# A change to a kernel

A Trainium2 kernel in raw Bass. Each change is traced through the code before it is run; then its result is given, and at the end why.

## The inputs

From the reference program:

~~~python
kernel_name = 'mk_adaln_d2_jaxref_r4_72da56'
~~~

The reference program's inputs, by name, type and shape:

~~~text
L0_attn_x: float32 [8, 1024, 256]
L0_attn_ln_gamma: float32 [256]
L0_attn_ln_beta: float32 [256]
L0_attn_light_qkv_w: float32 [256, 1536]
L0_attn_light_out_w: float32 [512, 256]
L0_attn_q_route_tok: float32 [256]
L0_attn_kv_route_tok: float32 [256]
L0_attn_heavy_gamma: float32 [256]
L0_attn_heavy_q_w: float32 [256, 512]
L0_attn_heavy_kv_w: float32 [8, 128, 256]
L0_attn_heavy_null_kv: float32 [2, 8, 64]
L0_attn_heavy_out_w: float32 [512, 256]
L0_attn_null_q_token: float32 [256]
L0_ffn_Win: float32 [256, 64]
L0_ffn_bin_: float32 [64]
L0_ffn_W1: float32 [64, 16]
L0_ffn_b1: float32 [64, 16]
L0_ffn_W2: float32 [64, 16]
L0_ffn_b2: float32 [64]
L0_ffn_Wout: float32 [64, 256]
L0_ffn_bout: float32 [256]
L0_c: float32 [8, 256]
L0_wmod: float32 [256, 1536]
L1_attn_Wq: float32 [256, 256]
L1_attn_Wk: float32 [256, 256]
L1_attn_Wv: float32 [256, 256]
L1_attn_q_gamma: float32 [16]
L1_attn_q_beta: float32 [16]
L1_attn_k_gamma: float32 [16]
L1_attn_k_beta: float32 [16]
L1_attn_Wo: float32 [256, 256]
L1_attn_bo: float32 [256]
L1_ffn_w1: float32 [1024, 256]
L1_ffn_b1: float32 [1024]
L1_ffn_w2: float32 [256, 1024]
L1_ffn_b2: float32 [256]
L1_c: float32 [8, 256]
L1_wmod: float32 [256, 1536]
~~~

## The kernel

This version passes the check below. Parts that the changes do not touch are left out, as marked.

~~~python
from contextlib import ExitStack
import math
import numpy as np
import concourse.bass as bass
from concourse import mybir
F32 = mybir.dt.float32
BF16 = mybir.dt.bfloat16
F32R = mybir.dt.float32r
I32 = mybir.dt.int32
U32 = mybir.dt.uint32
ALU = mybir.AluOpType
ACT = mybir.ActivationFunctionType
AX_X = mybir.AxisListType.X
P = 128
B, N, D = 8, 1024, 256
T = N // P
KD = D // P
H0, DH = 8, 64
HD = H0 * DH
WIN = 64
NPAD = N + 2 * WIN
NQ = 256
NITER, EPS, EPS0, DECAY = 20, 0.03, 4.0, 0.7
EFF_K = min(NQ * 9.0 / 8.0, N)
H1, HD1 = 16, 16
G1 = 4
NG = H1 // G1
KS = 6 * HD1
KA = KS + 2
F1 = 1024
FT = F1 // P
NH, TH = N // 2, T // 2
ZONE_B = 13648
ARENA = 22864
MU, INNER = 64, 16
NEG = -1e30
LOG_K = math.log(max(EFF_K, 1e-20))
FLOOR_EXP = 87.4
C_LNG, C_LNB, C_HG, C_BIN, C_W1, C_B1, C_W2, C_B2, C_FB1 = 0, 2, 4, 6, 7, 15, 23, 31, 32
NCOLS = 40
R_NULL, R_BOUT, R_BO, R_B2 = (i * D for i in range(4))
R_GB = 4 * D
NROWS = R_GB + 4 * HD1
UNITS = TH * H0 // 2
def at(base, start, shape, dt=F32):
    n = int(np.prod(shape))
    v = base[:, start:start + (n if dt != BF16 else n // 2)]
    if dt != F32:
        v = v.bitcast(dt)
    names = " ".join(f"x{i}" for i in range(len(shape)))
    return v.rearrange(f"p ({names}) -> p {names}", **{f"x{i}": s for i, s in enumerate(shape)})
def zone(base, start):
    pos = [start]
    def view(shape, dt=F32):
        v = at(base, pos[0], shape, dt)
        pos[0] += int(np.prod(shape)) // (2 if dt == BF16 else 1)
        assert pos[0] <= ARENA
        return v
    return view
STEPS = {
    "begin": 1, "start": 1, ("light", 0): 17 + 2 * (UNITS + 6), ("light", 1): 12 + 2 * (UNITS + 6),
    ("att", 0): 10 + 6 + 1 + 16 + 2 + 6, ("att", 1): 26 + 10 + 1 + 32 + 2 + 6,
    "hrows": 16, "heavy": 58, "chain": 42, ("mlp1", 0): 24, ("mlp1", 1): 24, "hnorm": 10,
}
PACE = {('light', 0): (1.88, 0.9), ('light', 1): (1.0, 1.1), ('att', 0): (1.79, 0.9, 0.72), ('att', 1): (1.0, 1.15, 0.72)}
FIRST = {('light', 0): (3.01, 0.54), ('light', 1): (1.2, 1.1)}
CHAIN_AHEAD = (12, 2)
HROWS_BEHIND_MLP, HEAVY_BEHIND_HROWS, HEAVY_BEHIND_ATT, HNORM_BEHIND_ATT, ATT_BEHIND_MLP, MLP_BEHIND_LIGHT = (9, 12, 15, 46, 14, 2)
LOAD_STEP = 8
LAG = 14
def steps_of(key):
    return STEPS[key[0] if key[0] in STEPS else (key[0], key[2])]
def pace_of(key, n, pace):
    if key[0] == "light":
        return (PACE if key[1] else FIRST)[key[0], key[2]][n >= (17, 12)[key[2]]]
    if key[0] == "att":
        f = len(first_fills(key[2])) + 1
        return PACE[key[0], key[2]][(n >= f) + (n >= f + NG * TH * (key[2] + 1))]
    return pace
def schedule():
    lanes, gate = [[], [], []], {}
    for b in range(B):
        lanes[0] += [("begin", b, 0), ("start", b, 0), ("light", b, 0), ("light", b, 1), ("att", b, 0), ("att", b, 1)]
        lanes[1] += [("hrows", b, 0), ("heavy", b, 0)] * (b == 0) + [("chain", b, 0), ("chain", b, 2), ("mlp1", b, 0)]
        lanes[1] += [("heavy", b + 1, 0)] * (b + 1 < B) + [("mlp1", b, 1)]
        lanes[2] += [("chain", b, 1), ("chain", b, 3)] + [("hrows", b + 1, 0), ("hnorm", b + 1, 0)] * (b + 1 < B)
        if b:
            gate["start", b, 0] = [(("hnorm", b, 0), 10)]
            gate["hrows", b, 0] = [(("mlp1", b - 1, 0), HROWS_BEHIND_MLP)]
            gate["heavy", b, 0] = [(("hrows", b, 0), HEAVY_BEHIND_HROWS), (("att", b - 1, 1), HEAVY_BEHIND_ATT)]
            gate["hnorm", b, 0] = [(("att", b - 1, 1), HNORM_BEHIND_ATT)]
        for q in range(4):
            light = ("light", b, q // 2)
            gate["chain", b, q] = [(("heavy", b, 0), steps_of(("heavy", b, 0))), (light, steps_of(light) - CHAIN_AHEAD[q % 2])]
            if b:
                gate["chain", b, q].append((("mlp1", b - 1, 1), 24))
        gate["att", b, 0] = [(("chain", b, 0), 42), (("chain", b, 1), 42)]
        gate["att", b, 1] = [(("chain", b, 2), 42), (("chain", b, 3), 42), (("mlp1", b, 0), ATT_BEHIND_MLP)]
        gate["mlp1", b, 0] = [(("att", b, 0), steps_of(("att", b, 0)) - 2), (("chain", b, 3), 42)]
        gate["mlp1", b, 1] = [(("att", b, 1), steps_of(("att", b, 1)))] + [(("light", b + 1, 0), MLP_BEHIND_LIGHT)] * (b + 1 < B)
    gate["hrows", 0, 0] = [(("begin", 0, 0), 1)]
    order, done, lag, credit, pace = [], {}, {}, 0.0, 1.0
    def reached(wants):
        return all(done.get(key, 0) >= n for key, n in wants)
    def turn(lane):
        key = lanes[lane][0]
        n = done.get(key, 0)
        if n == 0 and not reached(gate.get(key, [])):
            return
        if (key[0] == "hnorm" or key[0] == "chain" and key[1] == 0 and key[2] < 2) and lag.setdefault(key, LAG) > 0:
            lag[key] -= 1
            return
        if key[0] == "chain" and key[2] == 3 and n == 41 and not reached([(("chain", key[1], 2), 42), (("att", key[1], 0), 22)]):
            return
        if key[0] == "mlp1" and key[2] == 0 and n == 1 and not reached([(("att", key[1], 0), steps_of(("att", key[1], 0)))]):
            return
        if key[0] == "light" and key[1] > 0 and key[2] == 0 and n == LOAD_STEP and not reached([(("heavy", key[1], 0), steps_of(("heavy", key[1], 0)))]):
            return
        order.append(key)
        done[key] = n + 1
        if n + 1 == steps_of(key):
            lanes[lane].pop(0)
    while any(lanes):
        if lanes[0]:
            pace = pace_of(lanes[0][0], done.get(lanes[0][0], 0), pace)
            credit += pace
        while credit >= 1.0 and lanes[0]:
            turn(0)
            credit -= 1.0
        for lane in range(1, 3):
            if lanes[lane]:
                turn(lane)
    return order
def take(stages):
    live, left = {}, {}
    for key in ORDER:
        if key[0] not in stages:
            continue
        if key not in live:
            live[key], left[key] = stages[key[0]](key[1], key[2]), steps_of(key)
        next(live[key])
        left[key] -= 1
        if left[key] == 0:
            assert next(live[key], None) is None, key
def qkv_uses(c):
    out = [("q", m, c * NH + WIN, (c + 1) * NH + WIN) for m in range(4)]
    for m in range(4):
        out.append(("k", m, c * NH + P, (c + 1) * NH + P))
        if c == 0:
            out.append(("k", m, 0, P))
    return out + [("v", j, 0, 0) for j in range(c, TH + 1)]
def on_act(n):
    return (n + 1) % 2 == 1
def qkv_counts(c):
    uses = qkv_uses(c)
    return (sum(k == "q" or on_act(n) for n, (k, *_) in enumerate(uses)), sum(k == "q" or not on_act(n) for n, (k, *_) in enumerate(uses)))
QKV_A, QKV_V = ([qkv_counts(c)[i] for c in range(2)] for i in range(2))
QKV_T = [len(qkv_uses(c)) for c in range(2)]
SLOT_LOADS = [sum((NG * c + g) % 3 == s for c in range(2) for g in range(NG)) for s in range(3)]
def slot(c, g):
    return (NG * c + g) % 3
def group_loaded(b, c, g):
    before = sum(slot(*divmod(i, NG)) == slot(c, g) for i in range(NG * c + g + 1))
    return 32 * (SLOT_LOADS[slot(c, g)] * b + before)
def att_base(b, c, g):
    return b * NG * 3 * TH + c * NG * TH + g * TH * (c + 1)
CHAIN_T = ("m_n2", "win", "wfo", "p_n2", "qk0", "qk1", "v", "sp0", "sp1")
CHAIN_V = ("hadd", "m_st", "m_ag", "m_ep", "m_no") + tuple(f"g{j}" for j in range(INNER // 2 + 1)) + (
    "xa", "p_st", "p_ag", "p_ep", "p_no", "v1", "hs", "ta0", "ta1", "ad0", "rs0", "r0", "ad1", "rs1", "r1", "rr0", "rr1")
CHAIN_A = ("m_ev", "s") + tuple(f"l{j}" for j in range(INNER // 2)) + ("p_ev", "qc0", "qc1", "ln", "rs", "hi0", "mi0", "hi1", "mi1")
CHAIN_P = ("m_pow", "m_bi", "xa", "p_pow", "p_bi", "qq0", "qq1", "ro0", "ro1", "lo0", "lo1")
CHAIN_BANKS = {(0, 0): (5, 6), (0, 1): (7, 6), (1, 0): (6,), (1, 1): (7,)}
SPLIT_DMAS = 10
def chain_bank(c, j, op):
    banks = CHAIN_BANKS[c, j]
    return banks[CHAIN_T.index(op) % len(banks)]
def nth(ops, n, op):
    return len(ops) * n + ops.index(op) + 1
MAX_BANKS = (4, 5)
def fills(c):
    kinds = ["D"] + ["F0", "F1", "F2", "F3"] * c + ["E"]
    return [(kind, h) for kind in kinds for h in range(G1)] + [("O", p) for p in range(G1 // 2)]
def fill_base(b, c, g):
    return NG * (b * (len(fills(0)) + len(fills(1))) + (len(fills(0)) if c else 0)) + g * len(fills(c))
AHEAD = (6, 10)
LAST_FILLS = ((1, 5, 9), (4, 13, 21))
def first_fills(c):
    return [(0, *f) for f in fills(c)] + [(1, *f) for f in fills(c)[:AHEAD[c]]]
def fills_beside(c, step, h):
    first = 0
    for g, last in enumerate(LAST_FILLS[c]):
        if first <= step <= last:
            todo, steps = fills(c)[0 if g else AHEAD[c]:], last - first + 1
            mine = todo[len(todo) * (step - first) // steps:len(todo) * (step - first + 1) // steps]
            return [(g + 1, *f) for j, f in enumerate(mine) if j * G1 // len(mine) == h]
        first = last + 1
    return []
def parts_beside(c, step):
    return LAST_FILLS[c].index(step) + 1 if step in LAST_FILLS[c] else None
def row_beside(c, step):
    return parts_beside(c, step - 1)
ORDER = schedule()
class Semaphores:
    def __init__(self, nc):
        self.nc, self.stack, self.held = nc, ExitStack(), []
    def __call__(self, name):
        self.held.append(self.stack.enter_context(self.nc.semaphore(name)))
        return self.held[-1]
    def close(self):
        nums = range(min(s.num for s in self.held), max(s.num for s in self.held) + 1)
        self.nc.gpsimd.dma_reset(nums)
        self.nc.gpsimd.sem_clear(nums)
        self.nc.all_engine_barrier()
        self.stack.close()
def adaln_kernel(nc, a, out):
    ctx = ExitStack()
    with ctx:
# ... lines 218 to 232 left out
        cols = sb("cols", [P, NCOLS])
# ... lines 234 to 272 left out
        arena = sb("arena", [P, ARENA])
# ... lines 274 to 284 left out
        wmod = at(arena, 0, [2, KD, 6 * D])
        w1r = at(arena, 6144, [FT, D])
        w2r = at(arena, 8192, [KD, F1])
        modr = at(arena, 10240, [12 * D])
        sgn = at(arena, 13312, [FT * D + KD * F1], BF16)
        sg, sc, cT = (at(arena, 15360 + 32 * i, [2, KD, B]) for i in range(3))
        cs = at(arena, 22528, [P])
        tokc = at(arena, 22656, [KD, 2])
# ... lines 293 to 300 left out
        xs = [at(arena, 16384 + T * D * i, [T, D]) for i in range(3)] + [xt[:, :, :], xn[:, :, :]]
# ... lines 302 to 309 left out
        with nc.Block() as block:
            @block.vector
            def _(v):
# ... lines 313 to 345 left out
                def modulate(u):
# ... lines 347 to 349 left out
                    v.tensor_tensor(x, x, mods[u // 4][:, u % 4, 1].unsqueeze(1).broadcast_to([P, T, D]), ALU.mult).then_inc(r_mul, 1)
# ... lines 351 to 389 left out
            def _(s):
# ... lines 391 to 408 left out
                def take_scores(u):
                    if u:
                        s.wait_ge(r_cs, 16 * u)
                    for h in range(2):
                        s.wait_ge(r_dot, 2 * u + h + 1)
                        s.activation(s_row[:, h * NH:(h + 1) * NH], bank[4 + h][0:2, :], ACT.Copy).then_inc(r_row, 1)
# ... lines 415 to 417 left out
                def take_rows(q):
                    s.wait_ge(t_rows, q + 1)
                    s.activation(modr[0:B, q * 512:(q + 1) * 512], bank[7][0:B, :], ACT.Copy).then_inc(a_rows, 1)
# ... lines 421 to 494 left out
            def _(g):
# ... lines 496 to 499 left out
                def shift(u):
                    x = xs[u % XB]
                    g.wait_ge(r_mul, u + 1)
                    g.tensor_tensor(x, x, mods[u // 4][:, u % 4, 0].unsqueeze(1).broadcast_to([P, T, D]), ALU.add).then_inc(r_add, 1)
# ... lines 504 to 511 left out
            def _(sp):
# ... lines 513 to 519 left out
                sp.dma_start(cols[:, :], a["cols"]).then_inc(in_const, 16)
# ... lines 521 to 564 left out
        wtmp = [at(arena, 16384 + F1 * i, [F1]) for i in range(2)]
# ... lines 566 to 568 left out
        group, lower = at(arena, 0, [P]), at(arena, 128, [P])
        iota = at(arena, 256, [NQ])
        tokv = at(arena, 512, [T])
        cu, cex, cw, m1, m2, r1, posm = (at(arena, 1152 + 128 * i, [P]) for i in range(7))
# ... lines 573 to 577 left out
        row, row8 = at(arena, 2048, [P])[0:1, :], at(arena, 2176, [2 * B])[0:1, :]
        zero = at(arena, 2304, [P])
        posT = at(arena, 2432, [2 * B, T])
        val = at(arena, 5120, [2 * B * T, 5], BF16)
        scT, rest = at(arena, 5440, [2 * B * T]), at(arena, 5568, [2 * B * T])
        iotab = at(arena, 5696, [NQ], BF16)
        parts5 = at(arena, 5824, [4 * B, 5])
        off = at(arena, 5984, [4 * B])
        hot = [[at(arena, 3072 + NQ // 2 * (i + T * s), [NQ], BF16) for i in range(T)] for s in range(2)]
# ... lines 587 to 594 left out
        def vector_hnorm(v):
            def hnorm(b, _):
# ... lines 597 to 619 left out
            return hnorm
        def gpsimd_hnorm(g):
            def hnorm(b, _):
# ... lines 623 to 631 left out
            return hnorm
        with nc.Block() as block:
# ... lines 634 to 651 left out
            def _(v):
# ... lines 653 to 687 left out
                def center():
# ... lines 689 to 694 left out
                    for k in range(KD):
                        v.tensor_tensor(v4[:, k], v4[:, k], wm[:, k].unsqueeze(2).broadcast_to([P, 2 * H1, HD1]), ALU.subtract).then_inc(v_wqk, 1)
# ... lines 697 to 738 left out
                give_pe(v.tensor_copy(row.rearrange("o (g t) -> o g t", t=T), row8.unsqueeze(2).broadcast_to([1, 2 * B, T])))
# ... lines 740 to 766 left out
                for shift in list(range(29, 0, -2)) + [0]:
                    nk = 4 if shift else 2
                    settle()
                    step(v.scalar_tensor_tensor(out=candi[:, 0:nk], in0=digit[:, 0:nk], scalar=shift, in1=thri.broadcast_to([P, nk]),
# ... lines 771 to 819 left out
                step(v.tensor_copy(rest.rearrange("p (g t) -> p g t", t=T), tokv.unsqueeze(1).broadcast_to([P, 2 * B, T])))
# ... lines 821 to 846 left out
            def _(g):
                cosr, sinr = rope1[:, 0], rope1[:, 1]
                for i in range(2):
                    gm = rows[:, R_GB + 2 * i * HD1:R_GB + (2 * i + 1) * HD1]
                    bt = rows[:, R_GB + (2 * i + 1) * HD1:R_GB + (2 * i + 2) * HD1]
                    bc = lambda w, m: w.unsqueeze(1).broadcast_to([P, T, m])
# ... lines 853 to 874 left out
            def _(s):
                s.preload_act_table_set("natural_log_exp_and_others")
                for it in range(1, NITER):
# ... lines 878 to 881 left out
                    for n, (m, c0, nn) in enumerate(TURNS):
                        if TURN_STEP[n] + 1 == it:
# ... lines 884 to 886 left out
                            s.activation(dst, bank[6 + n % 2][:, 0:nn * P].rearrange("p (c q) -> p c q", q=P), ACT.Copy).then_inc(b_take, 1)
# ... lines 888 to 958 left out
        view = zone(arena, 0)
# ... lines 960 to 968 left out
        view = zone(arena, 0)
# ... lines 970 to 978 left out
        view = zone(arena, ZONE_B)
# ... lines 980 to 982 left out
        HB = ZONE_B + 4100
        view = zone(arena, HB)
# ... lines 985 to 989 left out
        view = zone(arena, HB)
# ... lines 991 to 994 left out
        nullg = at(arena, ZONE_B + 8960, [D])
        class Lane:
            def __init__(self, j):
                z = ZONE_B + 4608 * j
                view = zone(arena, z)
                self.sT, self.rl, self.gT = view([2 * P]), [view([2 * P]) for _ in range(2)], view([2 * P])
                self.xpair = view([2, D])
                view = zone(arena, z)
# ... lines 1003 to 1010 left out
        lane = [Lane(j) for j in range(2)]
        g1, xn2m = at(arena, ZONE_B, [FT, NH]), at(arena, ZONE_B + FT * NH, [TH, D])
        hT2x = at(arena, HB + 1536, [KD, NH])
        hT2h = nc.alloc_sbuf_tensor_at("hT2h", [P, KD, NH], F32R, offset=xh_at)
        hT2l = nc.alloc_sbuf_tensor_at("hT2l", [P, KD, NH], F32R, offset=arena_at + 4 * (HB + 1536), align_bytes=4)
        xadd2 = [at(arena, HB + 3088 + i * D, [D]) for i in range(2)]
# ... lines 1017 to 1027 left out
        def tri_no(b, c, g, kt_, pr):
            return ((2 * b + c) * NG + g) * 2 * TH + (kt_ - TH * c) * 2 + pr
# ... lines 1030 to 1034 left out
        with nc.Block() as block:
            @block.tensor
            def _(t):
# ... lines 1038 to 1058 left out
                def light(b, c):
# ... lines 1060 to 1095 left out
                    def scores(n):
# ... lines 1097 to 1104 left out
                        left[bk] = [(v_soft, UNITS * H + n + 1)]
                    def turn(n):
                        for w in left[2]:
                            t.wait_ge(*w)
                        t.wait_ge(p_norm0, UNITS * H + n + 1)
# ... lines 1110 to 1112 left out
                        left[2] = [(a_pt if n % 2 else v_pt, (UNITS * H + n) // 2 + 1)]
                    def weigh(n):
# ... lines 1115 to 1119 left out
                        t.wait_ge(a_pt if n % 2 else v_pt, (UNITS * H + n) // 2 + 1)
# ... lines 1121 to 1132 left out
                    for n in range(UNITS + 6):
                        if n < UNITS:
                            scores(n)
                        if 0 <= n - 3 < UNITS:
                            turn(n - 3)
                        yield
                        if 0 <= n - 4 < UNITS:
# ... lines 1140 to 1143 left out
                def heavy(b, _):
# ... lines 1145 to 1253 left out
                def chain(b, q):
                    c, j = divmod(q, 2)
                    n, L, x0 = 2 * b + c, lane[j], TH * c + 2 * j
# ... lines 1257 to 1330 left out
                def att(b, c):
# ... lines 1332 to 1336 left out
                    def fill(g, kind, h, wide=32):
# ... lines 1338 to 1346 left out
                        if kind == "D":
                            for r in range(0, P, wide):
                                t.matmul(bank[bk][r:r + wide], identb[:, r:r + wide], cmask[:, :].unsqueeze(1).broadcast_to([P, TH, P]), start=True, stop=True)
# ... lines 1350 to 1364 left out
                    def row_of(g):
                        G = (2 * b + c) * NG + g
# ... lines 1367 to 1373 left out
                    def score(g, kt_, h):
                        G = (2 * b + c) * NG + g
# ... lines 1376 to 1387 left out
                    def times_v(g, kt_):
# ... lines 1389 to 1402 left out
                        left[3] = [(a_og, (2 * b + c) * NG + g + 1)]
                    def normalize(g):
                        G = (2 * b + c) * NG + g
# ... lines 1406 to 1415 left out
                    for n, f in enumerate(first_fills(c)):
# ... lines 1417 to 1425 left out
                    for g in range(NG):
# ... lines 1427 to 1442 left out
                    normalize(NG - 1)
                    yield
                    for k in range(KD):
# ... lines 1446 to 1448 left out
                        t.wait_ge(v_oc, (2 * b + c + 1) * NG)
# ... lines 1450 to 1464 left out
                def mlp1(b, c):
# ... lines 1466 to 1495 left out
                take({"start": start, "light": light, "heavy": heavy, "chain": chain, "att": att, "mlp1": mlp1})
            @block.vector
            def _(v):
# ... lines 1499 to 1501 left out
                def turn_norm(b, c):
                    H = 2 * b + c
                    v.wait_ge(t_hT, 2 * H + 2)
                    v.tensor_scalar(hT[:, 1, WIN + c * NH:WIN + (c + 1) * NH], bank[2 * c + 1], cols[:, C_LNG + 1:C_LNG + 2], cols[:, C_LNB + 1:C_LNB + 2],
                                    ALU.mult, ALU.add).then_inc(v_hT, 1)
                def light(b, c):
# ... lines 1508 to 1526 left out
                    def soften(n):
                        i, sl = n // (H0 // 2), n % 4
                        mk = wmask[:, 0 if (c, i) == (0, 0) else 2 if (c, i) == (1, TH - 1) else 1]
                        v.wait_ge(t_s0, UNITS * H + n + 1)
                        if H or n >= 2:
                            v.wait_ge(a_exp0, UNITS * H + n - 1)
# ... lines 1533 to 1537 left out
                    def turned(n):
                        if n % 2 == 0:
                            v.wait_ge(t_turn0, UNITS * H + n + 1)
                            if H or n >= 2:
                                v.wait_ge(t_pv0, UNITS * H + n - 1)
                            v.tensor_copy(pt[n % 2].rearrange("p c q -> p (c q)"), bank[2]).then_inc(v_pt, 1)
                    def invert(n):
                        sl = n % 4
                        v.wait_ge(a_exp0, UNITS * H + n + 1)
                        if H or n >= 4:
                            v.wait_ge(p_norm0, UNITS * H + n - 3)
# ... lines 1549 to 1556 left out
                    for n in range(UNITS + 6):
                        if n < UNITS:
                            soften(n)
                        if 0 <= n - 3 < UNITS:
                            turned(n - 3)
                        if 0 <= n - 1 < UNITS:
# ... lines 1563 to 1567 left out
                def hrows(b, _):
# ... lines 1569 to 1588 left out
                def heavy(b, _):
# ... lines 1590 to 1596 left out
                    def rope(j):
# ... lines 1598 to 1600 left out
                        cs_ = lambda lo, hi: ropeg[:, j, lo:hi].unsqueeze(1).broadcast_to([P, H0, hi - lo])
# ... lines 1602 to 1691 left out
                def chain(b, q):
                    c, j = divmod(q, 2)
                    n, L, x0 = 2 * b + c, lane[j], TH * c + 2 * j
# ... lines 1695 to 1723 left out
                    v.tensor_copy(L.gT, cols[:, C_B2:C_B2 + 1].broadcast_to([P, 2 * P])).then_inc(done, 1)
                    yield
                    yield
                    for k in range(INNER // 2):
                        v.wait_ge(a_chain[j], nth(CHAIN_A, n, f"l{k}"))
                        v.wait_ge(done, nth(CHAIN_V, n, f"g{k}"))
                        v.scalar_tensor_tensor(out=L.gT, in0=L.rl[k % 2], scalar=cols[:, C_W2 + k:C_W2 + k + 1], in1=L.gT,
# ... lines 1731 to 1733 left out
                    v.tensor_tensor(L.xpair, bank[chain_bank(c, j, "wfo")].rearrange("p (t d) -> p t d", d=D), gates[:, 1].unsqueeze(1).broadcast_to([P, 2, D]),
# ... lines 1735 to 1753 left out
                    def table(tab, i):
                        return tab[:, i, x0:x0 + 2].unsqueeze(2).broadcast_to([P, 2, H1, HD1])
# ... lines 1756 to 1761 left out
                    def scale(i):
                        v.wait_ge(done, nth(CHAIN_V, n, f"ad{i}"))
                        v.wait_ge(a_chain[j], nth(CHAIN_A, n, "rs"))
                        rs4 = L.hs.rearrange("p (t h) -> p t h", t=2)[:, :, i * H1:(i + 1) * H1].unsqueeze(3).broadcast_to([P, 2, H1, HD1])
# ... lines 1766 to 1789 left out
                def att(b, c):
# ... lines 1791 to 1794 left out
                    def fill(g, kind, h):
                        G = (2 * b + c) * NG + g
# ... lines 1797 to 1813 left out
                    def parts_of(g, taken):
                        G = (2 * b + c) * NG + g
# ... lines 1816 to 1823 left out
                    def row_of(g):
                        G = (2 * b + c) * NG + g
# ... lines 1826 to 1829 left out
                    def normalize(g):
                        G = (2 * b + c) * NG + g
# ... lines 1832 to 1838 left out
                        v.tensor_tensor(oc[:, :, g * G1 * HD1:(g + 1) * G1 * HD1].rearrange("p t (h d) -> p t h d", d=HD1),
                                        ov[:, :, :, 0:HD1], rc.unsqueeze(3).broadcast_to([P, TH, G1, HD1]), ALU.mult).then_inc(v_oc, 1)
# ... lines 1841 to 1847 left out
                    for n, f in enumerate(first_fills(c)):
# ... lines 1849 to 1855 left out
                    for g in range(NG):
# ... lines 1857 to 1869 left out
                    normalize(NG - 1)
# ... lines 1871 to 1881 left out
                def mlp1(b, c):
# ... lines 1883 to 1896 left out
                take({"start": start, "light": light, "hrows": hrows, "heavy": heavy, "chain": chain, "att": att, "mlp1": mlp1,
                      "hnorm": vector_hnorm(v)})
            @block.scalar
            def _(s):
# ... lines 1901 to 1908 left out
                def turn_norm(b, c):
                    H = 2 * b + c
                    s.wait_ge(t_hT, 2 * H + 1)
                    s.activation(hT[:, 0, WIN + c * NH:WIN + (c + 1) * NH], bank[2 * c], ACT.Identity, scale=cols[:, C_LNG:C_LNG + 1],
                                 bias=cols[:, C_LNB:C_LNB + 1]).then_inc(a_hT, 1)
                def light(b, c):
                    H = 2 * b + c
                    tn = sum(QKV_T) * b + (QKV_T[0] if c else 0)
                    for n, (kind, m, lo, hi) in enumerate(qkv_uses(c)):
# ... lines 1918 to 1920 left out
                        if kind == "q":
                            s.wait_ge(t_qkv, tn + n + 1)
                            s.wait_ge(p_zero, 2 * (b + 1))
                            s.activation(qt[0:DH, m, 0, :], bank[bk][0:DH], ACT.Copy, scale=DH ** -0.5).then_inc(a_qkv, 1)
                        elif on_act(n):
# ... lines 1926 to 1928 left out
                            if kind == "k":
                                s.activation(kt[:, m, lo - c * NH:hi - c * NH], bank[bk][:, 0:hi - lo], ACT.Copy).then_inc(a_qkv, 1)
                            else:
                                s.activation(vt[:, m, :, 0:DH], bank[bk].rearrange("p (h d) -> p h d", d=DH), ACT.Copy).then_inc(a_qkv, 1)
                        yield
                    def soften(n):
                        sl = n % 4
                        s.wait_ge(v_soft, UNITS * H + n + 1)
                        if H or n >= 3:
                            s.wait_ge(t_turn0, UNITS * H + n - 2)
                        if H or n >= 4:
                            s.wait_ge(v_rec0, UNITS * H + n - 3)
# ... lines 1941 to 1945 left out
                    def turned(n):
                        if n % 2:
                            s.wait_ge(t_turn0, UNITS * H + n + 1)
                            if H or n >= 2:
                                s.wait_ge(t_pv0, UNITS * H + n - 1)
                            s.activation(pt[n % 2].rearrange("p c q -> p (c q)"), bank[2], ACT.Copy).then_inc(a_pt, 1)
                    def weigh(n):
                        i, p_ = divmod(n, H0 // 2)
                        if p_ == H0 // 2 - 1:
                            s.wait_ge(t_pv0, UNITS * H + n + 1)
                            if H or i:
                                s.wait_ge(t_o0, TH * H + i)
                            s.activation(onT.rearrange("p c q -> p (c q)"), bank[3 + i % 2], ACT.Copy).then_inc(a_on, 1)
                    for n in range(UNITS + 6):
                        if n < UNITS:
                            soften(n)
                        if 0 <= n - 3 < UNITS:
                            turned(n - 3)
                        yield
                        if 0 <= n - 4 < UNITS:
                            weigh(n - 4)
                        yield
                def heavy(b, _):
# ... lines 1969 to 1971 left out
                    for j in range(4):
                        if j % 2:
                            s.wait_ge(t_hx, 4 * b + j + 1)
                            for k in range(KD):
                                ins = s.activation(nT[:, j // 2, k], bank[6 + j // 2][:, k * NQ:(k + 1) * NQ], ACT.Copy, scale=cols[:, C_HG + k:C_HG + k + 1])
                            ins.then_inc(a_nT, 1)
                        yield
                    def turn_qk(j):
# ... lines 1980 to 1982 left out
                        if j < 2:
                            s.wait_ge(v_hset, b + 1)
                            s.activation(qz[0:DH, :, 0, q0:q0 + P], bv[0:DH], ACT.Copy)
                            s.activation(qz[DH:P, :, 1, q0:q0 + P], bv[DH:P], ACT.Copy).then_inc(a_hqkT, 1)
                        else:
                            s.activation(kh[:, :, 1 + q0:1 + q0 + P], bv, ACT.Copy).then_inc(a_hqkT, 1)
                    for j in range(6):
                        yield
                        if 1 <= j < 5:
# ... lines 1992 to 1995 left out
                            s.activation(hqk[:, j - 1], bank[7], ACT.Copy, scale=DH ** -0.5 if j < 3 else 1.0).then_inc(a_hqk, 1)
# ... lines 1997 to 2020 left out
                def norm_half(b, c, banks):
# ... lines 2022 to 2029 left out
                    for k in range(KD):
                        s.wait_ge(v_nx if k else a_nx, H + 1)
                        s.activation(hT2h[:, k], hT2x[:, k], ACT.Copy).then_inc(a_n2, 1)
                    yield
                def chain(b, q):
                    c, j = divmod(q, 2)
                    n, L = 2 * b + c, lane[j]
# ... lines 2037 to 2049 left out
                    s.activation(L.sT, bank[chain_bank(c, j, "win")][:, 0:2 * P], ACT.Identity, bias=cols[:, C_BIN:C_BIN + 1]).then_inc(done, 1)
                    yield
                    s.wait_ge(done, nth(CHAIN_A, n, "s"))
                    for k in range(INNER // 2):
                        if k >= 2:
                            s.wait_ge(v_chain[j], nth(CHAIN_V, n, f"g{k - 1}"))
                        s.activation(L.rl[k % 2], L.sT, ACT.Relu, scale=cols[:, C_W1 + k:C_W1 + k + 1], bias=cols[:, C_B1 + k:C_B1 + k + 1]).then_inc(done, 1)
                        yield
                    for _ in range(8):
                        yield
                    turned("p", 2)
                    yield
                    yield
                    for i in range(2):
                        s.wait_ge(t_chain[j], nth(CHAIN_T, n, f"qk{i}"))
                        s.activation(L.QC[:, i], bank[chain_bank(c, j, f"qk{i}")], ACT.Copy).then_inc(done, 1)
                        yield
                    for _ in range(2):
                        yield
                    s.wait_ge(v_chain[j], nth(CHAIN_V, n, "hs"))
                    exp_tables()
                    s.activation(L.hs, L.hs, ACT.Ln, scale=1.0 / HD1, bias=eps5[:, 0:1]).then_inc(done, 1)
                    yield
                    s.wait_ge(done, nth(CHAIN_A, n, "ln"))
                    s.activation(L.hs, L.hs, ACT.Exp, scale=-0.5).then_inc(done, 1)
                    yield
                    for _ in range(5):
                        yield
                    def high(i):
                        s.wait_ge(t_chain[j], nth(CHAIN_T, n, f"sp{i}"))
                        s.activation(L.parts[0][:, 2 * i:2 * i + 2], bank[chain_bank(c, j, f"sp{i}")].rearrange("p (m n) -> p m n", m=2), ACT.Copy).then_inc(done, 1)
                    def middle(i):
                        s.wait_ge(v_chain[j], nth(CHAIN_V, n, f"rr{i}"))
                        s.activation(L.parts[1][:, 2 * i:2 * i + 2], L.T1.rearrange("p t (m n) -> p (t m) n", n=2 * P)[:, 2 * i:2 * i + 2], ACT.Copy).then_inc(done, 1)
                    if n:
                        s.wait_ge(split_out[1 - c][j], 16 * SPLIT_DMAS * (b + c))
                    high(0)
                    yield
                    middle(0)
                    high(1)
                    yield
                    middle(1)
                    yield
                    yield
                def att(b, c):
                    def score(g, kt_, h):
                        n, pn = score_no(b, c, g, kt_, h), pair_no(b, c, g, kt_, h // 2)
                        q0, w_ = width(c, kt_)
                        s.wait_ge(t_s1, n + 1)
                        if h % 2 == 0 and pn >= 4:
                            s.wait_ge(t_pv1, 2 * (pn - 3))
                        exp_tables()
                        s.activation(pp[pn % 4][:, h % 2, 0:w_], bank[n % 3][:, 0:w_], ACT.Exp).then_inc(a_exp1, 1)
                    def take_out(g):
                        G = (2 * b + c) * NG + g
                        s.wait_ge(t_pv1, score_no(b, c, g, TH * (c + 1) - 1, G1 - 1) + 1)
                        if G >= 2:
                            s.wait_ge(t_og, G - 1)
                        if g < 2:
                            s.wait_ge(t_o1, TH * (2 * b + c))
                        s.activation(og[G % 2], bank[3], ACT.Copy).then_inc(a_og, 1)
                    for _ in first_fills(c):
                        yield
                    yield
                    for g in range(NG):
                        steps = TH * (c + 1)
                        for kt_ in range(steps):
                            for h in range(G1):
                                score(g, kt_, h)
                            if g > 0 and kt_ == 0:
                                take_out(g - 1)
                            yield
                    take_out(NG - 1)
                    yield
                    yield
                    for k in range(KD):
                        s.wait_ge(t_oc, 2 * (2 * b + c) + k + 1)
                        s.wait_ge(t_og, (2 * b + c + 1) * NG)
                        uses = NG * (len(fills(c)) + 2) + k + 1
                        s.activation(ocT[:, k], bank[MAX_BANKS[uses % 2]], ACT.Copy).then_inc(a_oc, 1)
                        yield
                    for i in range(TH):
                        yield
                def mlp1(b, c):
                    H = 2 * b + c
                    banks = MLP1_BANKS[c]
                    yield from norm_half(b, c, banks)
                    if c == 0:
                        s.wait_ge(split_out[1][0], 16 * SPLIT_DMAS * (b + 1))
                    for m in range(FT):
                        s.wait_ge(t_w1, FT * H + m + 1)
                        gelu_tables[0] = True
                        s.activation(g1[:, m], bank[banks[m % len(banks)]], ACT.Gelu, scale=alpha1[:, m:m + 1],
                                     bias=cols[:, C_FB1 + m:C_FB1 + m + 1]).then_inc(a_g, 1)
                        yield
                    for i in range(TH):
                        yield
                        yield
                take({"start": start, "light": light, "heavy": heavy, "chain": chain, "att": att, "mlp1": mlp1})
            @block.gpsimd
            def _(g):
                def start(b, _):
                    if b:
                        g.wait_ge(t_o1, 2 * TH * b)
                    g.memset(hT[:, :, 0:WIN], 0.0)
                    g.memset(hT[:, :, WIN + N:NPAD], 0.0).then_inc(p_zero, 1)
                    g.wait_ge(p_zero, 2 * b + 1)
                    g.memset(qt[0:DH, :, 1], 0.0)
                    g.memset(qt[DH:P, :, 0], 0.0).then_inc(p_zero, 1)
                    g.wait_ge(p_zero, 2 * (b + 1))
                    g.wait_ge(gate2_in, 16 * (b + 1))
                    g.tensor_tensor(gbias[:, 1], rows[:, R_BO:R_BO + D], gates[:, 2], ALU.mult).then_inc(p_bias2, 1)
                    yield
                def light(b, c):
                    H = 2 * b + c
                    if c == 1:
                        g.wait_ge(t_s0, UNITS * H)
                        g.tensor_copy(kt[:, :, 0:P], kt[:, :, NH:NH + P]).then_inc(p_halo, 1)
                        g.wait_ge(t_pv0, UNITS * H)
                        g.tensor_copy(vt[:, 0], vt[:, TH]).then_inc(p_halo, 1)
                    for _ in qkv_uses(c):
                        yield
                    def normalize(n):
                        sl = n % 4
                        g.wait_ge(v_rec0, UNITS * H + n + 1)
                        g.tensor_tensor(pm[n % 3], pm[n % 3], rcl[:, 2 * sl:2 * sl + 2].unsqueeze(2).broadcast_to([P, 2, 2 * P]), ALU.mult).then_inc(p_norm0, 1)
                    def project(i):
                        g.wait_ge(v_o0, TH * H + i + 1)
                        g.wait_ge(x_in[c], 16 * (b + 1))
                        x = xt[:, TH * c + i]
                        g.tensor_tensor(x, x, xadd, ALU.add).then_inc(p_o0, 1)
                    for n in range(UNITS + 6):
                        if 0 <= n - 1 < UNITS:
                            normalize(n - 1)
                        yield
                        if n >= 8 and n % 4 == 0:
                            project(n // 4 - 2)
                        yield
                def hrows(b, _):
                    if b:
                        g.wait_ge(t_n2, 4 * b - 2)
                        g.wait_ge(split_out[1][0], 16 * SPLIT_DMAS * b)
                        g.wait_ge(p_chain[1], nth(CHAIN_P, 2 * b - 1, "lo1"))
                    for j in range(4):
                        g.indirect_dma_start(out=rg[:, j], out_offset=None, in_=h_d,
                                             in_offset=bass.IndirectOffsetOnAxis(ap=idx_all[:, 0, 4 * b + j:4 * b + j + 1], axis=0)).then_inc(g_in[j], 16)
                        yield
                    for j in range(4):
                        g.indirect_dma_start(out=ropeg[:, j], out_offset=None, in_=a["rope0"],
                                             in_offset=bass.IndirectOffsetOnAxis(ap=idx_all[:, 1, 4 * b + j:4 * b + j + 1], axis=0)).then_inc(rope_in[j], 16)
                        yield
                    g.wait_ge(gate01_in, 16 * (b + 1))
                    if b:
                        g.wait_ge(split_out[1][1], 16 * SPLIT_DMAS * b)
                    g.tensor_tensor(nullg, rows[:, R_NULL:R_NULL + D], gates[:, 0], ALU.mult).then_inc(p_const, 1)
                    g.tensor_tensor(gbias[:, 0], rows[:, R_BOUT:R_BOUT + D], gates[:, 1], ALU.mult).then_inc(p_const, 1)
                    yield
                    yield
                    g.wait_ge(v_hrn, b + 1)
                    g.tensor_tensor(rn, rn, mhalf[:, 0:4], ALU.pow).then_inc(p_hrn, 1)
                    for _ in range(6):
                        yield
                def heavy(b, _):
                    if b:
                        g.wait_ge(t_w2, TH * (2 * b - 1))
                    for j in range(4):
                        yield
                    for j in range(6):
                        yield
                        if 1 <= j < 5:
                            x4, r = (w.rearrange("p (h d) -> p h d", d=DH) for w in (hqk[:, j - 1], rt1))
                            g.wait_ge(a_hqk, 4 * b + j)
                            g.wait_ge(rope_in[j - 1], 16 * (b + 1))
                            if j > 1:
                                g.wait_ge(v_hrot, 4 * b + j - 1)
                            g.tensor_tensor(r, x4, ropeg[:, j - 1, 0:DH].unsqueeze(1).broadcast_to([P, H0, DH]), ALU.mult).then_inc(p_hrot, 1)
                        yield
                    def head_normalize(n):
                        sl = n % 4
                        g.wait_ge(v_hrc, 16 * b + n + 1)
                        g.tensor_tensor(ph[n % 6][:, 1:NQ + 1], ph[n % 6][:, 1:NQ + 1], rch[:, sl:sl + 1].broadcast_to([P, NQ]), ALU.mult).then_inc(p_hn, 1)
# ... lines 2231 to 2251 left out
                def add_bias(b, c, bias, gate):
# ... lines 2253 to 2257 left out
                    g.tensor_tensor(x, x, btmp.unsqueeze(1).broadcast_to([P, TH, D]), ALU.add).then_inc(p_bias, 1)
                    g.wait_ge(p_bias, q + 1)
                def chain(b, q):
                    c, j = divmod(q, 2)
                    n, L, x0 = 2 * b + c, lane[j], TH * c + 2 * j
                    x = xt[:, x0:x0 + 2]
                    done = p_chain[j]
                    def statistics(op, bias):
# ... lines 2266 to 2271 left out
                        g.tensor_tensor(x, x, bias.unsqueeze(1).broadcast_to([P, 2, D]), ALU.add).then_inc(done, 1)
# ... lines 2273 to 2295 left out
                    def rotate(i):
                        x4, b4 = (w[:, :, i * D:(i + 1) * D].rearrange("p t (h d) -> p t h d", d=HD1) for w in (L.QC, L.T2))
                        tb = lambda lo, hi: tabB[:, i, x0:x0 + 2, lo:hi].unsqueeze(2).broadcast_to([P, 2, H1, hi - lo])
# ... lines 2299 to 2312 left out
                def att(b, c):
                    for _ in first_fills(c):
                        yield
                    yield
                    for gr in range(NG):
# ... lines 2318 to 2335 left out
                def mlp1(b, c):
# ... lines 2337 to 2348 left out
                take({"start": start, "light": light, "hrows": hrows, "heavy": heavy, "chain": chain, "att": att, "mlp1": mlp1,
                      "hnorm": gpsimd_hnorm(g)})
# ... lines 2351 to 2356 left out
            def _(sp):
# ... lines 2358 to 2361 left out
                def load_group(b, c, g):
# ... lines 2363 to 2366 left out
                    i = NG * c + g
                    if i >= 3:
                        sp.wait_ge(t_pv1, score_no(b, *divmod(i - 3, NG), TH * ((i - 3) // NG + 1) - 1, G1 - 1) + 1)
# ... lines 2370 to 2373 left out
                def put_row(b, c, g):
                    G = (2 * b + c) * NG + g
# ... lines 2376 to 2391 left out
                def hrows(b, _):
# ... lines 2393 to 2401 left out
                    sp.dma_start(heavy_d.rearrange("(t p) d -> p t d", p=P), nullg.unsqueeze(1).broadcast_to([P, T, D])).then_inc(fill_in, 16)
                    for _ in range(4):
                        yield
                def heavy(b, _):
# ... lines 2406 to 2414 left out
                def light(b, c):
                    for n in range(steps_of(("light", b, c))):
# ... lines 2417 to 2419 left out
                def chain(b, q):
                    c, j = divmod(q, 2)
                    n, L, x0 = 2 * b + c, lane[j], TH * c + 2 * j
                    def put(dst, row, i, m0):
                        sp.dma_start(dst[:, :, row, x0 * P:(x0 + 2) * P].rearrange("(m h) d n -> (h d) m n", m=2), L.parts[i][:, m0:m0 + 2]).then_inc(split_out[c][j], 16)
                    def put_rows(dst, rows_, i, m0):
                        n_rows = len(range(6)[rows_])
                        for m in range(2):
                            heads = slice(m * P // HD1, (m + 1) * P // HD1)
                            sp.dma_start(dst[heads, :, rows_, x0 * P:(x0 + 2) * P].rearrange("h d r n -> (h d) r n"),
                                         L.parts[i][:, m0 + m].unsqueeze(1).broadcast_to([P, n_rows, 2 * P])).then_inc(split_out[c][j], 16)
# ... lines 2431 to 2454 left out
                def att(b, c):
                    if c == 0:
                        sp.wait_ge(t_o0, 2 * TH * (b + 1))
                        for ones in (at(arena, 3 * G1 * NH // 2, [G1 * N]), hTf[:, 0:G1 * N // 2]):
# ... lines 2459 to 2462 left out
                    for n, _ in enumerate(first_fills(c)):
# ... lines 2464 to 2467 left out
                    for g in range(NG):
                        for kt_ in range(TH * (c + 1)):
                            if g > 0 and kt_ == 0 and g + 2 < NG:
# ... lines 2471 to 2478 left out
                def mlp1(b, c):
                    H = 2 * b + c
                    for _ in range(steps_of(("mlp1", b, c)) - 1):
# ... lines 2482 to 2490 left out
                take({"begin": begin, "hrows": hrows, "heavy": heavy, "light": light, "chain": chain, "att": att, "mlp1": mlp1})
# ... lines 2492 to 2495 left out
def kernel(**inputs):
# ... lines 2497 to 2504 left out
    arrays = {
# ... lines 2506 to 2518 left out
        "cols": np.concatenate([two(p("ln_gamma")), two(p("ln_beta")), two(p("heavy_gamma")),
# ... lines 2520 to 2556 left out
~~~

## The check

Each version is built for the chip and then run in the instruction-level simulator with its race detector on. The run must end, and the outputs must be finite and agree with the reference within bounds. A version can fail by a data race, a semaphore race, a deadlock, NaN or inf, wrong values, a read of memory that it has not written, or a refusal by the build. The simulator fills memory that was never written with NaN and refuses most reads of bytes that still belong to an earlier tile. The race detector takes semaphore waits and drains, with what follows from them, as order. Queue order serves between TensorE's matmuls and transposes, except in the row-tile case below; on another engine it does not order a compute instruction's write after an earlier compute instruction's read, whatever the distance. It also counts as data races, when nothing orders them, two engines on one PSUM bank and 32-partition quadrant, reads included; two matmuls from different row tiles of one tiling mode into one bank and quadrant; and two Pool instructions in which different Q7 cores both read or both write the same 16 partitions, the cores being counted from each operand's start partition. A wait on an engine's compute instruction covers its earlier compute instructions. Most reads of SBUF or PSUM bytes last written under another tensor's name are refused, padding included.

## Change 1, to the kernel above

~~~diff
--- before.py
+++ after.py
@@ -2139,6 +2139,7 @@
                     for m in range(FT):
                         s.wait_ge(t_w1, FT * H + m + 1)
                         gelu_tables[0] = True
+                        s.activation(arena[:, HB + 1600:HB + 1664], cols[:, 0:1].broadcast_to([P, 64]), ACT.Copy)
                         s.activation(g1[:, m], bank[banks[m % len(banks)]], ACT.Gelu, scale=alpha1[:, m:m + 1],
                                      bias=cols[:, C_FB1 + m:C_FB1 + m + 1]).then_inc(a_g, 1)
                         yield
~~~

### Trace

1. One hunk, in the ScalarE `mlp1`. Inside `for m in range(FT)`, after `s.wait_ge(t_w1, FT * H + m + 1)` and before the Gelu, it adds an `ACT.Copy` from `cols[:, 0:1]` broadcast to 64 columns into `arena[:, HB + 1600:HB + 1664]`. It has no increment. No semaphore, PSUM bank or shape changes.

2. Address of the write. `ZONE_B` = 13648 and `HB = ZONE_B + 4100` = 17748, so the columns are 19348 to 19411, in fp32 units. `ARENA` is 22864, so the write is in bounds. It covers 64 × 4 = 256 bytes per partition.

3. Legality. Output and input are both [128, 64] fp32 in SBUF, which ScalarE can read and write. `cols` was loaded by `sp.dma_start(cols[:, :], a["cols"])` in an earlier block. Copy appears in every table set, by the Trainium skill's ScalarE page, so the Gelu set still serves it. Nothing for the build to refuse is visible here.

4. Who owns these columns during `mlp1`?
   - `g1 = at(arena, ZONE_B, [FT, NH])` spans 13648 to 17743, so the Gelu output is not touched.
   - `xn2m` starts at 13648 + 4096 = 17744 and holds 1024 words, ending at 18767. Not touched.
   - `xadd2` starts at `HB + 3088` = 20836. Not touched.
   - `hT2x = at(arena, HB + 1536, [KD, NH])` starts at 19284 and holds 2 × 512 words, ending at 20307. It contains 19348 to 19411.
   - `hT2l` is placed at `arena_at + 4 * (HB + 1536)` with shape [P, KD, NH] in F32R, so it has exactly the same bytes.

   The new write therefore lands on `hT2l[:, 0, 64:128]` (19348 − 19284 = 64), also `hT2x[:, 0, 64:128]`.

5. Are those bytes dead once the Gelu loop begins? `norm_half` runs `s.activation(hT2h[:, k], hT2x[:, k], ACT.Copy)` and finishes before the loop, so ScalarE no longer needs `hT2x`. The names and the layout give `hT2h` as the F32R high part and `hT2l` as the remainder laid over `hT2x`, both operands for the first MLP product. TensorE's `mlp1` lines and VectorE's are left out, so the precise matmul order is not visible. An F32R tensor of [P, KD, NH] has the moving-operand shape for FT output blocks of 128 rows × 512 columns, and each block m contracts over both k with all 512 columns. The low part is then needed for every m from 0 to 7, not only the first.

6. First trip, b = 0, c = 0, H = 0, m = 0. ScalarE waits for `t_w1` ≥ 1. By the usual cover of earlier instructions, block 0's matmuls have finished. Block 1's have not been waited for: its completion would be `t_w1` = 2. The write to `hT2l[:, 0, 64:128]` is thus unordered with block 1's reads. Does a bank wait hold TensorE back? The destination is `bank[banks[m % len(banks)]]`; with more than one bank, block 1 goes to a different bank and can start at once. Even a wait for `a_g` would order only later blocks' reads after this write, leaving them to read clobbered values.

7. Middle trip, m = 3. The wait is `t_w1` ≥ 4, covering blocks 0 to 3; blocks 4 to 7 still need the low part. The same unordered pair exists with block 4.

8. Last trip, m = 7. The wait is `t_w1` ≥ 8, after all eight blocks. This write is ordered after this half's reads. The seven earlier ones are not closed by it.

9. Could another failure come sooner? The copied values are `cols[:, 0]`, finite LayerNorm gains, so NaN is not the first symptom. A later block's read through `hT2l` would also meet bytes last written under `arena`, which the check refuses, and its sums would be wrong. Yet TensorE can start block 1 as soon as block 0 ends, while ScalarE must first receive the semaphore. The conflicting accesses are probably already unordered and overlapping at m = 0.

10. Other neighbours. The new copy and the Gelu write disjoint columns, and `cols` is only read. The Gelu's `a_g` count is unchanged, so no wait starves and no deadlock appears.

11. Weighing. The write hits the live low half of the MLP input in trips 0 to 6, with no wait on the remaining readers. The forecast is a data race between ScalarE's write and TensorE's reads of `hT2l`. A refused read under the other name is the next most likely symptom, then wrong values. The uncertainty rests on TensorE's omitted lines.

Verdict before the run: it fails with a data race (chance of passing: 4 in 100).

### Result

The version read memory that it had not written, or went out of bounds.

~~~text
RuntimeError: Attempt to read data for sbuf tensor hT2l_2369 (id: 47) accessed memory that's potentially conflicting with
  - arena (line 222, 
~~~

## Trying a fix

Steps 4 to 6 found this fault, and step 9 names the symptom: `hT2l_2369` (id 47) is read after `arena` (line 222; the message is cut there) was written over it. The copy needs bytes that are dead and ordered: those its own Gelu then fills.

~~~diff
--- before.py
+++ after.py
@@ -1010,4 +1010,7 @@
                 self.hs = small[:, 512 + 64 * j:576 + 64 * j]
         lane = [Lane(j) for j in range(2)]
+        prep_sems = Semaphores(nc)
+        a_prep = prep_sems("a_prep")
+        ctx.callback(prep_sems.close)
         g1, xn2m = at(arena, ZONE_B, [FT, NH]), at(arena, ZONE_B + FT * NH, [TH, D])
         hT2x = at(arena, HB + 1536, [KD, NH])
@@ -2140,5 +2143,6 @@
                         s.wait_ge(t_w1, FT * H + m + 1)
                         gelu_tables[0] = True
-                        s.activation(arena[:, HB + 1600:HB + 1664], cols[:, 0:1].broadcast_to([P, 64]), ACT.Copy)
+                        s.activation(g1[:, m, 0:64], cols[:, 0:1].broadcast_to([P, 64]), ACT.Copy).then_inc(a_prep, 1)
+                        s.wait_ge(a_prep, FT * H + m + 1)
                         s.activation(g1[:, m], bank[banks[m % len(banks)]], ACT.Gelu, scale=alpha1[:, m:m + 1],
                                      bias=cols[:, C_FB1 + m:C_FB1 + m + 1]).then_inc(a_g, 1)
~~~

The copy stays inside the Gelu's output, behind every wait the Gelu has, so no new engine pair arises and `hT2l` stays intact. The wait orders the two ScalarE writes; its count is `FT * H + m + 1`, 128 at the end. Consumers of `a_g` still see one increment per block. The new risk is the extra semaphore: its allocation beside the hidden ones and its clearing when `ctx` closes. Chance of passing: 82 in 100.

The patched version passed the check.

The run confirms that moving the copy into its own Gelu's output, `g1[:, m, 0:64]`, cures the fault; it was not run on a chip. The copy stays in all eight trips of each half, and its Gelu then overwrites what it wrote. The new semaphore `a_prep`, its wait and its closing were never tested apart, so whether two ScalarE writes need that wait is open.

## Why change 1 failed

The check's rule decides: most reads of bytes last written under another tensor's name are refused, this one included. Before the change, no printed line of the Gelu loop wrote outside `g1`, and that kernel passed, so no read through `hT2l` met bytes last written under another name. The added copy writes 64 columns of those bytes under `arena`.

A chip has no tensor names. If, as the layout suggests, the low part feeds every block, a chip would take layer-norm gains from `cols[:, 0:1]` in place of the low part for 64 tokens, in the `k` = 0 block only, and return wrong values. The matmul lines are not printed, and that was not run.

The trace in hindsight. Steps 4 to 7 found the overwritten bytes. Step 9 went wrong in ranking: "The conflicting accesses are probably already unordered and overlapping at m = 0." It named the refused read, then placed a guess about engine timing above it. Step 11 and the verdict carried that ranking into a forecast of a data race, which is not what the run reported. Missing order could make a race possible, but step 6 itself said that even with `a_g` ordering, later blocks would read the clobbered bytes. By that reasoning the name conflict needs no race at all: it needs only one later read, and nothing printed between the Gelu trips rewrites `hT2l`. Which fault the checker reports first when both exist is not fixed by the printed lines.

Step 3's appeal to Copy being in every table set is sound, and the patched version, which keeps the copy, passed. The arithmetic of steps 2 and 4 recounts correctly.

To carry over. When an added write goes through a base tensor over which another named tensor is allocated, compute the overlap in words and ask whether any later read uses the other name before the bytes are written again under that name; if one does, that read is likely refused, as most are, even where waits order it after the write, and where they do it should be ranked above a race.
